# A change to a kernel

A Trainium2 kernel in Tile for eight cores. Each change is traced through the code before it is run; then its result is given, and at the end why.

## The inputs

From the reference program:

~~~python
kernel_name = 'mk_xattn_ffn_d1_seqx_r4_ac5f2b'
~~~

The reference program's inputs, by name, type and shape, before any split over the cores:

~~~text
x: bfloat16 [128, 128, 256]
ctx_1024: bfloat16 [128, 128, 256]
L0_xattn_Wq: bfloat16 [256, 256]
L0_xattn_bq: bfloat16 [256]
L0_xattn_Wkv: bfloat16 [256, 512]
L0_xattn_bkv: bfloat16 [512]
L0_xattn_Wo: bfloat16 [256, 256]
L0_xattn_bo: bfloat16 [256]
L0_ffn_w_router: bfloat16 [256]
L0_ffn_w_block: bfloat16 [256, 256]
~~~

## The kernel

This version passes the check below.

~~~python
import concourse.bass as bass
import concourse.tile as tile
from concourse import mybir
from concourse.libnrt import ArmIdentity
from concourse.kernels.custom_comms.operand import get_peer_info
BF = mybir.dt.bfloat16
FH = mybir.dt.float16
F32 = mybir.dt.float32
ACTF = mybir.ActivationFunctionType
ALU = mybir.AluOpType
AX = mybir.AxisListType
ET = mybir.EngineType
NB = 16
GROUPS = [2, 2, 4, 4, 4]
SENDS = [4, 4, 2, 2, 2, 2]
def input_shard_spec():
    return {}
def kernel(tc, ins, outs):
    nc = tc.nc
    x, ctx = ins["x"], ins["ctx_1024"]
    out = outs[0]
    const = tc.alloc_tile_pool(name="const", bufs=1)
    big = tc.alloc_tile_pool(name="big", bufs=1)
    work = tc.alloc_tile_pool(name="work", bufs=2)
    small = tc.alloc_tile_pool(name="small", bufs=4)
    ps_s = tc.alloc_tile_pool(name="ps_s", bufs=2, space=bass.MemoryType.PSUM)
    ps_a = tc.alloc_tile_pool(name="ps_a", bufs=4, space=bass.MemoryType.PSUM)
    pid_x = nc.sync.partition_id()
    pid_c = nc.scalar.partition_id()
    x_sb = big.tile([128, NB, 256], BF, name="x_sb")
    c_sb = big.tile([128, NB, 256], BF, name="c_sb")
    wq = const.tile([128, 2, 256], BF, name="wq")
    wkv = const.tile([128, 2, 512], BF, name="wkv")
    wo = const.tile([128, 2, 256], BF, name="wo")
    wb = const.tile([128, 2, 256], BF, name="wb")
    bk16 = const.tile([128, 2], BF, name="bk16")
    bv0 = const.tile([128, 256], BF, name="bv0")
    bo_bc = const.tile([128, 256], BF, name="bo_bc")
    w16 = const.tile([128, 2], BF, name="w16")
    def load_w(eng, t, name):
        eng.dma_start(out=t[:], in_=ins[name][:, :].rearrange("(k p) n -> p k n", p=128))
    starts = [sum(GROUPS[:i]) for i in range(len(GROUPS))]
    def load_x(eng, dst, src, g):
        s = slice(starts[g], starts[g] + GROUPS[g])
        p = pid_x if eng is nc.sync else pid_c
        eng.dma_start(out=dst[:, s, :],
                      in_=src[bass.ds(p * NB + starts[g], GROUPS[g]), :, :].rearrange("b t e -> t b e"))
    load_x(nc.sync, x_sb, x, 0)
    load_x(nc.scalar, c_sb, ctx, 0)
    load_w(nc.sync, wq, "L0_xattn_Wq")
    load_w(nc.scalar, wkv, "L0_xattn_Wkv")
    nc.scalar.dma_start(out=bk16[:], in_=ins["L0_xattn_bkv"][0:256].rearrange("(m p) -> p m", p=128))
    nc.vector.memset(bv0[:], 0.0)
    nc.scalar.dma_start(out=bv0[0:1, :], in_=ins["L0_xattn_bkv"][256:512].rearrange("(o n) -> o n", o=1))
    nc.sync.dma_start(out=bo_bc[:], in_=ins["L0_xattn_bo"][:].rearrange("(o n) -> o n", o=1).to_broadcast([128, 256]))
    load_w(nc.sync, wo, "L0_xattn_Wo")
    load_x(nc.sync, x_sb, x, 1)
    load_x(nc.scalar, c_sb, ctx, 1)
    nc.sync.dma_start(out=w16[:], in_=ins["L0_ffn_w_router"][:].rearrange("(k p) -> p k", p=128))
    for g in range(2, len(GROUPS)):
        load_x(nc.sync, x_sb, x, g)
        load_x(nc.sync, c_sb, ctx, g)
    load_w(nc.sync, wb, "L0_ffn_w_block")
    ms = tc.manual_schedule(engines={ET.DVE, ET.Pool, ET.PE, ET.Activation})
    ms.__enter__()
    idf = const.tile([128, 128], F32, name="idf")
    idb = const.tile([128, 128], BF, name="idb")
    idh = const.tile([128, 128], FH, name="idh")
    msk = const.tile([128, 2], F32, name="msk")
    ones0 = const.tile([128, 128], BF, name="ones0")
    half = const.tile([128, 4], F32, name="half")
    nc.gpsimd.memset(idf[:], 0.0)
    nc.gpsimd.affine_select(out=idf[:], in_=idf[:], compare_op=ALU.not_equal, fill=1.0, base=0,
                            pattern=[[-1, 128]], channel_multiplier=1)
    nc.vector.memset(half[:], -0.5)
    nc.vector.memset(ones0[:], 0.0)
    nc.vector.memset(ones0[0:1, :], 1.0)
    nc.vector.tensor_copy(idb[:], idf[:])
    nc.vector.tensor_copy(idh[:], idf[:])
    idv = idf[:].rearrange("p (r a d) -> p a r d", r=4, a=2, d=16)
    for a in range(2):
        nc.vector.tensor_reduce(msk[:, a:a + 1], idv[:, a], axis=AX.XY, op=ALU.add)
    bk = const.tile([128, 2], F32, name="bk")
    wsel = const.tile([128, 2, 15], FH, name="wsel")
    wbc = const.tile([128, 2, 256], FH, name="wbc")
    avg = const.tile([128, 128], BF, name="avg")
    nc.gpsimd.memset(wsel[:], 0.0)
    nc.gpsimd.memset(avg[:], 1.0 / 256.0)
    vps = []
    for i in range(3):
        t = const.tile([128, 8, 2, 32], BF, name=f"vpad{i}")
        nc.gpsimd.memset(t[:], 0.0)
        vps.append(t)
    def centre():
        pw = ps_a.tile([128, 256], F32, name="pw", tag="a")
        for k in range(2):
            nc.tensor.matmul(pw[:], lhsT=avg[:], rhs=wb[:, k, :], start=(k == 0), stop=(k == 1))
        for k in range(2):
            nc.vector.tensor_tensor(wbc[:, k, :], wb[:, k, :], pw[:], ALU.subtract)
        pr = ps_a.tile([128, 2], F32, name="pr", tag="a")
        for k in range(2):
            nc.tensor.matmul(pr[:, k:k + 1], lhsT=avg[:], rhs=w16[:, 0:1], start=True, stop=False)
            nc.tensor.matmul(pr[:, k:k + 1], lhsT=avg[:], rhs=w16[:, 1:2], start=False, stop=True)
        dw = small.tile([128, 2], F32, name="dw")
        nc.vector.tensor_tensor(dw[:], w16[:], pr[:], ALU.subtract)
        nc.vector.tensor_scalar(wsel[:, :, 7], dw[:], -64.0, None, ALU.mult)
    x1_all = big.tile([128, NB, 256], FH, name="x1_all")
    xT_all = big.tile([128, NB, 2, 128], FH, name="xT_all")
    xb_all = big.tile([128, NB, 256], FH, name="xb_all")
    out_sb = big.tile([128, NB, 256], BF, name="out_sb")
    every = big.tile([128, 8, NB, 256], BF, name="every")
    mv2 = big.tile([128, NB, 2], F32, name="mv2")
    rstd2 = big.tile([128, NB], F32, name="rstd2")
    sm_all = big.tile([128, NB, 16], F32, name="sm_all")
    qk = {}
    st_ = {}
    exps = {}
    exd = {}
    pvd = {}
    pod = {}
    first_exp_after = {}
    def nosync(inst, prev):
        tc.add_manual_dep(inst.ins, prev.ins.name, mybir.DependencyInfo(mybir.DependencyClass.NoSync, mybir.DependencyReason.DATA),
                          reason="activation table order")
    def raw(i):
        return getattr(i, "inst", i)
    def a_ln(g, part=None):
        b0, n = starts[g], GROUPS[g]
        if part == 1:
            return a_xn(g)
        mv = small.tile([128, 4, 2], F32, name="mv")
        for i in range(n):
            st = small.tile([128, 6], F32, name="st")
            e = nc.vector.bn_stats(st[:], x_sb[:, b0 + i, :])
            if exps:
                nosync(e, exps[max(exps)])
            nc.vector.bn_aggr(mv[:, i, :], st[:])
        ve = small.tile([128, 4], F32, name="ve")
        nc.vector.tensor_scalar(ve[:, 0:n], mv[:, 0:n, 1], 1e-5, None, ALU.add)
        rstd = small.tile([128, 4], F32, name="rstd")
        nc.gpsimd.tensor_tensor(rstd[:, 0:n], ve[:, 0:n], half[:, 0:n], ALU.pow)
        st_[g] = (mv, rstd)
        if part is None:
            a_xn(g)
    def a_xn(g):
        b0, n = starts[g], GROUPS[g]
        mv, rstd = st_[g]
        nmr = small.tile([128, 4], F32, name="nmr")
        nc.vector.scalar_tensor_tensor(nmr[:, 0:n], mv[:, 0:n, 0], -1.0, rstd[:, 0:n], ALU.mult, ALU.mult)
        xn = work.tile([128, 4, 256], FH, name="xn", bufs=3)
        for i in range(n):
            eng = nc.vector if g <= 1 else nc.gpsimd
            eng.tensor_scalar(xn[:, i, :], x_sb[:, b0 + i, :], rstd[:, i:i + 1], nmr[:, i:i + 1], ALU.mult, ALU.add)
        st_[g] = xn
    def a_tr(g, part=None):
        b0, n = starts[g], GROUPS[g]
        if part != 1:
            xn = st_[g]
            pt = ps_a.tile([128, 2, 4, 128], FH, name="pt", tag="a")
            for k in range(2):
                for i in range(n):
                    nc.tensor.transpose(pt[:, k, i, :], xn[:, i, k * 128:(k + 1) * 128], idh[:])
            xnT = work.tile([128, 2, 4, 128], FH, name="xnT")
            nc.vector.tensor_copy(xnT[:, :, 0:n, :], pt[:, :, 0:n, :])
            st_[g, "x"] = xnT
        if part != 0:
            pc = ps_a.tile([128, 2, 4, 128], BF, name="pc", tag="a")
            for k in range(2):
                for i in range(n):
                    nc.tensor.transpose(pc[:, k, i, :], c_sb[:, b0 + i, k * 128:(k + 1) * 128], idb[:])
            cT = work.tile([128, 2, 4, 128], BF, name="cT", bufs=3)
            nc.vector.tensor_copy(cT[:, :, 0:n, :], pc[:, :, 0:n, :])
            st_[g, "c"] = cT
    def a_qk(g, part=None):
        n = GROUPS[g]
        if part != 1:
            qT = work.tile([128, 2, 4, 128], FH, name="qT", bufs=3)
        if part != 0:
            kT = work.tile([128, 2, 4, 128], FH, name="kT")
        for z in range(2):
            if part == 1 - z or part is None:
                w, rhs = (wkv, wq)[z], st_[g, "cx"[z]]
                for m in range(2):
                    p = ps_a.tile([128, 4, 128], F32, name="pp", tag="a")
                    for k in range(2):
                        nc.tensor.matmul(p[:, 0:n, :], lhsT=w[:, k, m * 128:(m + 1) * 128], rhs=rhs[:, k, 0:n, :],
                                         start=(k == 0), stop=(k == 1))
                    if z == 1:
                        nc.scalar.copy(qT[:, m, 0:n, :], p[:, 0:n, :])
                    else:
                        nc.scalar.activation(kT[:, m, 0:n, :], p[:, 0:n, :], ACTF.Identity, bias=bk[:, m:m + 1])
        if part != 0:
            kE = []
            for a in range(2):
                t = work.tile([128, 2, 4, 128], FH, name=f"kE{a}", bufs=3)
                eng = nc.vector if g <= 1 else nc.gpsimd
                eng.tensor_scalar(t[:, :, 0:n, :], kT[:, :, 0:n, :], msk[:, a:a + 1], 0.0, ALU.mult, ALU.add)
                kE.append(t)
            st_[g, "k"] = kE
        if part != 1:
            for i in range(n):
                qk[starts[g] + i] = (i, st_[g, "c"], qT, st_[g, "k"])
    state = {"gelu_last": None}
    def s_scores(b):
        i, cT, qT, kE = qk[b]
        ex = work.tile([128, 4, 2, 2, 128], BF, name="ex", bufs=4)
        for u in range(2):
            sc = ps_s.tile([128, 2, 2, 2, 128], F32, name="sc", tag="sc")
            for m in range(2):
                for a in range(2):
                    for rl in range(2):
                        r = 2 * u + rl
                        nc.tensor.matmul(sc[:, rl, m, a, :], lhsT=kE[a][32 * r:32 * r + 32, m, i, :],
                                         rhs=qT[32 * r:32 * r + 32, m, i, :], start=True, stop=True,
                                         tile_position=(32 * r, 0))
            e = nc.scalar.activation(ex[:, 2 * u:2 * u + 2], sc[:], ACTF.Exp, scale=0.25)
            if state["gelu_last"] is not None:
                nosync(e, state["gelu_last"])
                state["gelu_last"] = None
            exps[b] = e
        exd[b] = ex
    def s_v(b):
        i, cT, qT, kE = qk[b]
        pv = ps_a.tile([128, 256], F32, name="pv", tag="a")
        nc.tensor.matmul(pv[:], lhsT=ones0[:], rhs=bv0[:], start=True, stop=False)
        for k in range(2):
            nc.tensor.matmul(pv[:], lhsT=cT[:, k, i, :], rhs=wkv[:, k, 256:512], start=False, stop=(k == 1))
        return pv
    def s_sums(b):
        ex = exd[b]
        exf = ex[:].rearrange("p r m a q -> p (r m a) q")
        pm = ps_a.tile([128, 16, 8], F32, name="pm", tag="a")
        nq = 128
        for lv in range(1 + b % 2):
            nq //= 2
            t1 = work.tile([128, 16, nq], BF, name=f"t{lv}")
            nc.vector.tensor_tensor(t1[:], exf[:, :, 0:nq], exf[:, :, nq:2 * nq], ALU.add)
            exf = t1[:]
        for j in range(nq // 8):
            nc.tensor.matmul(pm[:], lhsT=idb[:], rhs=exf[:, :, 8 * j:8 * j + 8], start=(j == 0), stop=(j == nq // 8 - 1))
        sm = sm_all[:, b, :]
        nc.vector.tensor_reduce(sm, pm[:], axis=AX.X, op=ALU.add)
        rec = small.tile([128, 2, 4, 2], F32, name="rec")
        nc.vector.reciprocal(rec[:], sm.rearrange("p (r m a) -> p m r a", r=4, m=2))
        pv = s_v(b)
        vp = vps[b % 3]
        vv = bass.AP(tensor=vp[:].tensor, offset=vp[:].offset, ap=[vp[:].ap[0], [64, 8], [48, 2], [1, 16]])
        nc.vector.tensor_tensor(vv, pv[:].rearrange("p (g a d) -> p g a d", g=8, a=2),
                                rec[:].rearrange("p m r a -> p (m r) a").unsqueeze(3).to_broadcast([128, 8, 2, 16]),
                                ALU.mult)
    def s_xb(b):
        e = nc.gpsimd.tensor_tensor(xb_all[:, b, :], x_sb[:, b, :], bo_bc[:], ALU.add)
        nosync(e, exps[max(exps)])
    def s_av(b):
        ex = exd[b]
        vp = vps[b % 3]
        po = ps_a.tile([128, 2, 128], F32, name="po", tag="a")
        for m in range(2):
            for a in range(2):
                for r in range(4):
                    nc.tensor.matmul(po[32 * r:32 * r + 32, m, :], lhsT=vp[:, m * 4 + r, a, :],
                                     rhs=ex[:, r, m, a, :], start=(a == 0), stop=(a == 1),
                                     tile_position=(0, 32 * r))
        oT = work.tile([128, 2, 128], FH, name="oT")
        nc.scalar.copy(oT[:], po[:])
        pod[b] = oT
    def s_x1(b):
        oT = pod[b]
        p1 = ps_a.tile([128, 256], F32, name="p1", tag="a")
        nc.tensor.matmul(p1[:], lhsT=idh[:], rhs=xb_all[:, b, :], start=True, stop=False)
        for m in range(2):
            nc.tensor.matmul(p1[:], lhsT=oT[:, m, :], rhs=wo[:, m, :], start=False, stop=(m == 1))
        nc.scalar.copy(x1_all[:, b, :], p1[:])
        st = small.tile([128, 6], F32, name="st2")
        nc.vector.bn_stats(st[:], x1_all[:, b, :])
        nc.vector.bn_aggr(mv2[:, b, :], st[:])
    def s_xt(b):
        pz = ps_a.tile([128, 2, 128], FH, name="pz", tag="a")
        for k in range(2):
            nc.tensor.transpose(pz[:, k, :], x1_all[:, b, k * 128:(k + 1) * 128], idh[:])
        nc.vector.tensor_copy(xT_all[:, b], pz[:])
    def s_rstd(b0, n):
        ve = small.tile([128, 4], F32, name="ve2")
        nc.vector.tensor_scalar(ve[:, 0:n], mv2[:, b0:b0 + n, 1], 1e-5, None, ALU.add)
        nc.gpsimd.tensor_tensor(rstd2[:, b0:b0 + n], ve[:, 0:n], half[:, 0:n], ALU.pow)
    def topk(b0, n, pool):
        if pool is ps_s:
            buf = pool.tile([128, 2, 512], F32, name="tk", tag="sc")
            pR, pS = buf[0:8, 0, 0:128], buf[0:8, 1, 0:128]
        else:
            buf = pool.tile([8, 2, 128], F32, name="tk", tag="a")
            pR, pS = buf[:, 0, :], buf[:, 1, :]
        nc.tensor.matmul(pR[0:n], lhsT=rstd2[:, b0:b0 + n], rhs=idf[:], start=True, stop=True)
        for i in range(n):
            for k in range(2):
                nc.tensor.matmul(pS, lhsT=wsel[:, k, 7 - i:15 - i], rhs=xT_all[:, b0 + i, k, :],
                                 start=(i == 0 and k == 0), stop=(i == n - 1 and k == 1))
        rT = small.tile([8, 128], F32, name="rT")
        nc.vector.tensor_copy(rT[0:n], pR[0:n])
        ns = small.tile([8, 128], F32, name="ns")
        nc.vector.tensor_tensor(ns[0:n], pS[0:n], rT[0:n], ALU.mult)
        cur = ns
        for it in range(4):
            m8 = small.tile([8, 8], F32, name="m8")
            nc.vector.max(m8[0:n], cur[0:n])
            if it < 3:
                nx = small.tile([8, 128], F32, name="nx")
                nc.vector.match_replace(nx[0:n], m8[0:n], cur[0:n], -3.0e38)
                cur = nx
        sel = small.tile([8, 128], BF, name="sel")
        nc.vector.tensor_scalar(sel[0:n], ns[0:n], m8[0:n, 7:8], None, ALU.is_lt)
        return sel
    def topk2(b0, n, sel, pool):
        if pool is ps_s:
            pM = pool.tile([128, 2, 512], F32, name="pM", tag="sc")[:, 0, 0:8]
        else:
            pM = pool.tile([128, 8], F32, name="pM", tag="a")[:]
        nc.tensor.matmul(pM[:, 0:n], lhsT=sel[0:n, :], rhs=idb[0:n, 0:n], start=True, stop=True)
        rs = rstd2[:, b0:b0 + n]
        gs = small.tile([128, 8], F32, name="gs")
        nc.vector.tensor_tensor(gs[:, 0:n], pM[:, 0:n], rs, ALU.mult)
        us = small.tile([128, 8], F32, name="us")
        nc.vector.tensor_tensor(us[:, 0:n], rs, gs[:, 0:n], ALU.subtract)
        al = small.tile([128, 8], F32, name="al")
        nc.vector.tensor_scalar(al[:, 0:n], us[:, 0:n], 1.0, None, ALU.add)
        be = small.tile([128, 8], F32, name="be")
        nc.vector.scalar_tensor_tensor(be[:, 0:n], us[:, 0:n], -1.0, mv2[:, b0:b0 + n, 0], ALU.mult, ALU.mult)
        return gs, al, be
    def ffn(b0, j0, n, gs, al, be, after):
        last = None
        for j in range(j0, j0 + n, 2):
            buf = ps_s.tile([128, 2, 512], F32, name="ph", tag="sc")
            for i in range(j, j + 2):
                b = b0 + i
                ph = buf[:, i - j, 0:256]
                for k in range(2):
                    nc.tensor.matmul(ph, lhsT=xT_all[:, b, k, :], rhs=wbc[:, k, :], start=(k == 0), stop=(k == 1))
                gl = work.tile([128, 256], BF, name="gl")
                last = nc.scalar.activation(gl[:], ph, ACTF.Gelu_apprx_tanh, scale=gs[:, i:i + 1])
                nosync(last, after)
                y = work.tile([128, 256], BF, name="y")
                nc.gpsimd.tensor_scalar(y[:], x1_all[:, b, :], al[:, i:i + 1], be[:, i:i + 1], ALU.mult, ALU.add)
                nc.vector.tensor_tensor(out_sb[:, b, :], gl[:], y[:], ALU.add)
        return last
    arms = {ArmIdentity(k, n=128).logical: ArmIdentity(k, n=128) for k in range(128)}
    def route(logical):
        return get_peer_info(arms[logical].pa, arms[logical - logical % 8].pa)
    def exchange(pi, b0, n):
        recv = cc.sems[pi]
        for arm in tc.SwitchCoreId([ET.Pool], n=128):
            r = arm.logical % 8
            if r:
                pr = route(arm.logical)
                cc.remote_dma(every[:, r, b0:b0 + n, :], out_sb[:, b0:b0 + n, :], remote_sem=recv,
                              pid=pr.peer_pid, routing_id=pr.peer_routing_id, dma_engine_mask=pr.peer_dma_mask)
            else:
                if pi == 0:
                    cc.wait_entry_barrier(synchronizes=[every[:]])
                tot = sum(bin(route(arm.logical + j).peer_dma_mask).count("1") for j in range(1, 8))
                cc.wait_inc(recv, tot, acquire=[every[:, :, b0:b0 + n, :]])
        for arm in tc.SwitchCoreId([ET.SP], n=128):
            if arm.logical % 8 == 0:
                nc.sync.dma_start(out=out[b0:b0 + n, :, :].rearrange("b t e -> t b e"), in_=out_sb[:, b0:b0 + n, :])
                for r in range(1, 8):
                    nc.sync.dma_start(out=out[r * NB + b0:r * NB + b0 + n, :, :].rearrange("b t e -> t b e"),
                                      in_=every[:, r, b0:b0 + n, :])
    ms.__exit__(None, None, None)
    sstart = [sum(SENDS[:i]) for i in range(len(SENDS))]
    with tc.collective(replica_groups=[list(range(8))], shared_outs=[every[:]], sems=len(SENDS)) as cc:
        with tc.manual_schedule(engines={ET.DVE, ET.Pool, ET.PE, ET.Activation}):
            a_ln(0, 0)
            a_tr(0, 1)
            a_ln(0, 1)
            nc.vector.tensor_copy(bk[:], bk16[:])
            a_qk(0, 1)
            a_tr(0, 0)
            a_qk(0, 0)
            a_ln(1)
            a_tr(1, 1)
            a_tr(1, 0)
            a_qk(1)
        todo = {}
        for g in range(2, len(GROUPS)):
            p0 = starts[g]
            todo.setdefault(max(0, p0 - 8), []).append((a_ln, g))
            todo.setdefault(max(1, p0 - 3), []).append((a_tr, g))
            todo.setdefault(max(1, p0 - 2), []).append((a_qk, g))
        def send(pi):
            exchange(pi, sstart[pi], SENDS[pi])
        for t in range(NB + 4):
            if t == 13:
                state["gelu_last"] = ffn(0, 0, 8, *sel0, exps[12])
                send(0)
                send(1)
            if t < NB:
                s_scores(t)
            if t == NB:
                pre = nc.scalar.preload_act_table_set('gelu_apprx_tanh_and_others')
                nosync(pre, exps[NB - 1])
            if t == 3:
                centre()
            if 0 <= t - 4 < NB:
                s_xt(t - 4)
            if 0 <= t - 3 < NB:
                s_x1(t - 3)
            for f, g in todo.get(t, ()):
                f(g)
            if 0 <= t - 1 < NB:
                s_sums(t - 1)
            if 0 <= t - 2 < NB:
                s_av(t - 2)
                s_xb(t - 2)
            if t == 11:
                s_rstd(0, 4)
                s_rstd(4, 4)
                sel0 = topk(0, 8, ps_a)
            if t == 12:
                sel0 = topk2(0, 8, sel0, ps_a)
            if t == 15:
                s_rstd(8, 4)
                sel1 = topk(8, 4, ps_s)
            if t == 16:
                sel1 = topk2(8, 4, sel1, ps_s)
                ffn(8, 0, 2, *sel1, exps[NB - 1])
                send(2)
            if t == 17:
                ffn(8, 2, 2, *sel1, exps[NB - 1])
                send(3)
            if t == 19:
                s_rstd(12, 4)
                sel2 = topk(12, 4, ps_s)
                sel2 = topk2(12, 4, sel2, ps_s)
                ffn(12, 0, 2, *sel2, exps[NB - 1])
                send(4)
                ffn(12, 2, 2, *sel2, exps[NB - 1])
                send(5)
    for p in (ps_a, ps_s, small, work, big, const):
        p.release()
~~~

## The check

Each version is built for the chip and then run in the instruction-level simulator with its race detector on. The run must end, and the outputs must be finite and agree with the reference within bounds. A version can fail by a data race, a semaphore race, a deadlock, NaN or inf, wrong values, a read of memory that it has not written, or a refusal by the build. The simulator fills memory that was never written with NaN and refuses most reads of bytes that still belong to an earlier tile. Tile gives a tile its slot at its first write; tiles of one tag take their slots in the order in which the code first writes them, while other ready work may be reordered; a deadlock over slots is found when the kernel is built.

## Change 1, to the kernel above

~~~diff
--- before.py
+++ after.py
@@ -44,9 +44,10 @@
         s = slice(starts[g], starts[g] + GROUPS[g])
         p = pid_x if eng is nc.sync else pid_c
         eng.dma_start(out=dst[:, s, :],
-                      in_=src[bass.ds(p * NB + starts[g], GROUPS[g]), :, :].rearrange("b t e -> t b e"))
+                      in_=src[:, :, :].rearrange("(i r) t e -> r t i e", r=8)[bass.ds(p, 1), :, s, :])
     load_x(nc.sync, x_sb, x, 0)
     load_x(nc.scalar, c_sb, ctx, 0)
+    nc.scalar.preload_act_table_set('exp_and_others')
     load_w(nc.sync, wq, "L0_xattn_Wq")
     load_w(nc.scalar, wkv, "L0_xattn_Wkv")
     nc.scalar.dma_start(out=bk16[:], in_=ins["L0_xattn_bkv"][0:256].rearrange("(m p) -> p m", p=128))
@@ -72,6 +73,11 @@
     nc.gpsimd.memset(idf[:], 0.0)
     nc.gpsimd.affine_select(out=idf[:], in_=idf[:], compare_op=ALU.not_equal, fill=1.0, base=0,
                             pattern=[[-1, 128]], channel_multiplier=1)
+    warm = const.tile([128, 512], BF, name="warm")
+    nc.vector.memset(warm[:], 0.0)
+    wps = ps_s.tile([128, 2, 512], F32, name="wps", tag="sc")
+    for i in range(9):
+        nc.tensor.matmul(wps[:, i % 2, :], lhsT=warm[:, 0:128], rhs=warm[:], start=True, stop=True)
     nc.vector.memset(half[:], -0.5)
     nc.vector.memset(ones0[:], 0.0)
     nc.vector.memset(ones0[0:1, :], 1.0)
@@ -107,8 +113,7 @@
     x1_all = big.tile([128, NB, 256], FH, name="x1_all")
     xT_all = big.tile([128, NB, 2, 128], FH, name="xT_all")
     xb_all = big.tile([128, NB, 256], FH, name="xb_all")
-    out_sb = big.tile([128, NB, 256], BF, name="out_sb")
-    every = big.tile([128, 8, NB, 256], BF, name="every")
+    every = big.tile([128, NB, 8, 256], BF, name="every")
     mv2 = big.tile([128, NB, 2], F32, name="mv2")
     rstd2 = big.tile([128, NB], F32, name="rstd2")
     sm_all = big.tile([128, NB, 16], F32, name="sm_all")
@@ -129,12 +134,13 @@
         if part == 1:
             return a_xn(g)
         mv = small.tile([128, 4, 2], F32, name="mv")
+        st = small.tile([128, 4, 6], F32, name="st")
         for i in range(n):
-            st = small.tile([128, 6], F32, name="st")
-            e = nc.vector.bn_stats(st[:], x_sb[:, b0 + i, :])
+            e = nc.vector.bn_stats(st[:, i, :], x_sb[:, b0 + i, :])
             if exps:
                 nosync(e, exps[max(exps)])
-            nc.vector.bn_aggr(mv[:, i, :], st[:])
+        for i in range(n):
+            nc.vector.bn_aggr(mv[:, i, :], st[:, i, :])
         ve = small.tile([128, 4], F32, name="ve")
         nc.vector.tensor_scalar(ve[:, 0:n], mv[:, 0:n, 1], 1e-5, None, ALU.add)
         rstd = small.tile([128, 4], F32, name="rstd")
@@ -193,7 +199,7 @@
             kE = []
             for a in range(2):
                 t = work.tile([128, 2, 4, 128], FH, name=f"kE{a}", bufs=3)
-                eng = nc.vector if g <= 1 else nc.gpsimd
+                eng = nc.vector if g <= 2 else nc.gpsimd
                 eng.tensor_scalar(t[:, :, 0:n, :], kT[:, :, 0:n, :], msk[:, a:a + 1], 0.0, ALU.mult, ALU.add)
                 kE.append(t)
             st_[g, "k"] = kE
@@ -317,30 +323,30 @@
             pM = pool.tile([128, 8], F32, name="pM", tag="a")[:]
         nc.tensor.matmul(pM[:, 0:n], lhsT=sel[0:n, :], rhs=idb[0:n, 0:n], start=True, stop=True)
         rs = rstd2[:, b0:b0 + n]
+        rs1 = small.tile([128, 8], F32, name="rs1")
+        nc.vector.tensor_scalar(rs1[:, 0:n], rs, 1.0, None, ALU.add)
         gs = small.tile([128, 8], F32, name="gs")
         nc.vector.tensor_tensor(gs[:, 0:n], pM[:, 0:n], rs, ALU.mult)
         us = small.tile([128, 8], F32, name="us")
-        nc.vector.tensor_tensor(us[:, 0:n], rs, gs[:, 0:n], ALU.subtract)
+        nc.vector.tensor_tensor(us[:, 0:n], gs[:, 0:n], rs, ALU.subtract)
         al = small.tile([128, 8], F32, name="al")
-        nc.vector.tensor_scalar(al[:, 0:n], us[:, 0:n], 1.0, None, ALU.add)
+        nc.vector.scalar_tensor_tensor(al[:, 0:n], gs[:, 0:n], -1.0, rs1[:, 0:n], ALU.mult, ALU.add)
         be = small.tile([128, 8], F32, name="be")
-        nc.vector.scalar_tensor_tensor(be[:, 0:n], us[:, 0:n], -1.0, mv2[:, b0:b0 + n, 0], ALU.mult, ALU.mult)
+        nc.vector.tensor_tensor(be[:, 0:n], us[:, 0:n], mv2[:, b0:b0 + n, 0], ALU.mult)
         return gs, al, be
-    def ffn(b0, j0, n, gs, al, be, after):
+    def ffn(b0, j0, n, gs, al, be, after, ey=None, eo=None):
         last = None
-        for j in range(j0, j0 + n, 2):
-            buf = ps_s.tile([128, 2, 512], F32, name="ph", tag="sc")
-            for i in range(j, j + 2):
-                b = b0 + i
-                ph = buf[:, i - j, 0:256]
-                for k in range(2):
-                    nc.tensor.matmul(ph, lhsT=xT_all[:, b, k, :], rhs=wbc[:, k, :], start=(k == 0), stop=(k == 1))
-                gl = work.tile([128, 256], BF, name="gl")
-                last = nc.scalar.activation(gl[:], ph, ACTF.Gelu_apprx_tanh, scale=gs[:, i:i + 1])
-                nosync(last, after)
-                y = work.tile([128, 256], BF, name="y")
-                nc.gpsimd.tensor_scalar(y[:], x1_all[:, b, :], al[:, i:i + 1], be[:, i:i + 1], ALU.mult, ALU.add)
-                nc.vector.tensor_tensor(out_sb[:, b, :], gl[:], y[:], ALU.add)
+        for j in range(j0, j0 + n):
+            b = b0 + j
+            ph = ps_s.tile([128, 2, 512], F32, name="ph", tag="sc")
+            for k in range(2):
+                nc.tensor.matmul(ph[:, 0, 0:256], lhsT=xT_all[:, b, k, :], rhs=wbc[:, k, :], start=(k == 0), stop=(k == 1))
+            gl = work.tile([128, 256], BF, name="gl", bufs=4)
+            last = nc.scalar.activation(gl[:], ph[:, 0, 0:256], ACTF.Gelu_apprx_tanh, scale=gs[:, j:j + 1])
+            nosync(last, after)
+            y = work.tile([128, 256], BF, name="y", bufs=4)
+            (ey or nc.gpsimd).tensor_scalar(y[:], x1_all[:, b, :], al[:, j:j + 1], be[:, j:j + 1], ALU.mult, ALU.add)
+            (eo or nc.vector).tensor_tensor(every[:, b, 0, :], gl[:], y[:], ALU.add)
         return last
     arms = {ArmIdentity(k, n=128).logical: ArmIdentity(k, n=128) for k in range(128)}
     def route(logical):
@@ -351,63 +357,63 @@
             r = arm.logical % 8
             if r:
                 pr = route(arm.logical)
-                cc.remote_dma(every[:, r, b0:b0 + n, :], out_sb[:, b0:b0 + n, :], remote_sem=recv,
+                cc.remote_dma(every[:, b0:b0 + n, r, :], every[:, b0:b0 + n, 0, :], remote_sem=recv,
                               pid=pr.peer_pid, routing_id=pr.peer_routing_id, dma_engine_mask=pr.peer_dma_mask)
             else:
                 if pi == 0:
                     cc.wait_entry_barrier(synchronizes=[every[:]])
                 tot = sum(bin(route(arm.logical + j).peer_dma_mask).count("1") for j in range(1, 8))
-                cc.wait_inc(recv, tot, acquire=[every[:, :, b0:b0 + n, :]])
+                cc.wait_inc(recv, tot, acquire=[every[:, b0:b0 + n, 1:8, :]])
         for arm in tc.SwitchCoreId([ET.SP], n=128):
             if arm.logical % 8 == 0:
-                nc.sync.dma_start(out=out[b0:b0 + n, :, :].rearrange("b t e -> t b e"), in_=out_sb[:, b0:b0 + n, :])
-                for r in range(1, 8):
-                    nc.sync.dma_start(out=out[r * NB + b0:r * NB + b0 + n, :, :].rearrange("b t e -> t b e"),
-                                      in_=every[:, r, b0:b0 + n, :])
-    ms.__exit__(None, None, None)
+                nc.sync.dma_start(out=out[8 * b0:8 * (b0 + n), :, :].rearrange("b t e -> t b e"),
+                                  in_=every[:, b0:b0 + n, :, :].rearrange("p b r e -> p (b r) e"))
     sstart = [sum(SENDS[:i]) for i in range(len(SENDS))]
     with tc.collective(replica_groups=[list(range(8))], shared_outs=[every[:]], sems=len(SENDS)) as cc:
-        with tc.manual_schedule(engines={ET.DVE, ET.Pool, ET.PE, ET.Activation}):
-            a_ln(0, 0)
-            a_tr(0, 1)
-            a_ln(0, 1)
-            nc.vector.tensor_copy(bk[:], bk16[:])
-            a_qk(0, 1)
-            a_tr(0, 0)
-            a_qk(0, 0)
-            a_ln(1)
-            a_tr(1, 1)
-            a_tr(1, 0)
-            a_qk(1)
+        a_ln(0, 0)
+        a_xn(0)
+        a_tr(0, 1)
+        a_tr(0, 0)
+        nc.vector.tensor_copy(bk[:], bk16[:])
+        a_ln(1, 0)
+        a_qk(0, 1)
+        a_qk(0, 0)
+        a_xn(1)
+        s_scores(0)
+        a_tr(1, 1)
+        a_tr(1, 0)
+        a_ln(2, 0)
+        a_qk(1, 1)
+        a_qk(1, 0)
+        s_scores(1)
+        a_xn(2)
+        ms.__exit__(None, None, None)
         todo = {}
         for g in range(2, len(GROUPS)):
             p0 = starts[g]
-            todo.setdefault(max(0, p0 - 8), []).append((a_ln, g))
+            if g > 2:
+                todo.setdefault(max(2, p0 - 8), []).append((a_ln, g))
             todo.setdefault(max(1, p0 - 3), []).append((a_tr, g))
             todo.setdefault(max(1, p0 - 2), []).append((a_qk, g))
         def send(pi):
             exchange(pi, sstart[pi], SENDS[pi])
-        for t in range(NB + 4):
-            if t == 13:
-                state["gelu_last"] = ffn(0, 0, 8, *sel0, exps[12])
+        for t in range(1, NB):
+            if t == 14:
+                state["gelu_last"] = ffn(0, 0, 8, *sel0, exps[13])
                 send(0)
                 send(1)
-            if t < NB:
+            if t > 1:
                 s_scores(t)
-            if t == NB:
-                pre = nc.scalar.preload_act_table_set('gelu_apprx_tanh_and_others')
-                nosync(pre, exps[NB - 1])
             if t == 3:
                 centre()
-            if 0 <= t - 4 < NB:
+            if t >= 4:
                 s_xt(t - 4)
-            if 0 <= t - 3 < NB:
+            if t >= 3:
                 s_x1(t - 3)
             for f, g in todo.get(t, ()):
                 f(g)
-            if 0 <= t - 1 < NB:
-                s_sums(t - 1)
-            if 0 <= t - 2 < NB:
+            s_sums(t - 1)
+            if t >= 2:
                 s_av(t - 2)
                 s_xb(t - 2)
             if t == 11:
@@ -417,22 +423,34 @@
             if t == 12:
                 sel0 = topk2(0, 8, sel0, ps_a)
             if t == 15:
+                s_xb(14)
+                s_xb(15)
                 s_rstd(8, 4)
                 sel1 = topk(8, 4, ps_s)
-            if t == 16:
-                sel1 = topk2(8, 4, sel1, ps_s)
-                ffn(8, 0, 2, *sel1, exps[NB - 1])
-                send(2)
-            if t == 17:
-                ffn(8, 2, 2, *sel1, exps[NB - 1])
-                send(3)
-            if t == 19:
-                s_rstd(12, 4)
-                sel2 = topk(12, 4, ps_s)
-                sel2 = topk2(12, 4, sel2, ps_s)
-                ffn(12, 0, 2, *sel2, exps[NB - 1])
-                send(4)
-                ffn(12, 2, 2, *sel2, exps[NB - 1])
-                send(5)
+        last = exps[NB - 1]
+        with tc.manual_schedule(engines={ET.DVE, ET.Pool, ET.PE, ET.Activation}):
+            nc.scalar.preload_act_table_set('gelu_apprx_tanh_and_others')
+            s_xt(12)
+            s_x1(13)
+            s_sums(15)
+            s_av(14)
+            s_xt(13)
+            s_av(15)
+            s_x1(14)
+            sel1 = topk2(8, 4, sel1, ps_s)
+            ffn(8, 0, 2, *sel1, last, eo=nc.gpsimd)
+            send(2)
+            s_xt(14)
+            s_x1(15)
+            s_xt(15)
+            s_rstd(12, 4)
+            ffn(8, 2, 2, *sel1, last, eo=nc.gpsimd)
+            send(3)
+            sel2 = topk(12, 4, ps_a)
+            sel2 = topk2(12, 4, sel2, ps_a)
+            ffn(12, 0, 2, *sel2, last, ey=nc.vector)
+            send(4)
+            ffn(12, 2, 2, *sel2, last)
+            send(5)
     for p in (ps_a, ps_s, small, work, big, const):
         p.release()
~~~

### Trace

1. The hunks in order.
- `load_x`: new source index, block `8*i + p`, a 4-D source against a 3-D destination.
- `preload_act_table_set('exp_and_others')` on ScalarE.
- `warm` (1 KiB/partition) and `wps` (tag "sc"), nine matmuls.
- `out_sb` removed; `every` becomes `[128, NB, 8, 256]`.
- `a_ln`: one `st` of `[128,4,6]`.
- `kE` on VectorE for g = 2.
- `topk2`: new `rs1`, signs of `us` and `be`.
- `ffn`: one `ph` per block; `gl` and `y` with bufs 4; engines by argument; writes `every[:, b, 0, :]`.
- `exchange`: slot 0 is the source, slot r the destination, acquire `1:8`, one output DMA.
- Prologue order, late `ms.__exit__`, loop 1..15, manual tail.

2. Input and output index. `"(i r) t e -> r t i e", r=8` with `bass.ds(p, 1)` and `s` gives core p the blocks 8i+p. For p = 7, i = 15 this is 127, the last of 128 blocks. The output writes rows `8*b0:8*(b0+n)` from `(b r)`, so local block b of core r goes to 8b+r. For b0=14, n=2 the rows are 112..127, from 16 (b r) pairs. The maps agree. The source is `[1,128,n,256]` and the destination `[128,n,256]`: equal element counts and the same order apart from a leading one. Whether the DMA builder takes the extra unit dim is not printed; a residual risk.

3. PSUM space. "sc" tiles are 2×512×4 = 4096 B, two banks, two slots: four banks. "a" has four slots of one bank: eight in all, unchanged. `wps` is 4096 B too. Its matmuls read `warm` after `nc.vector.memset(warm[:], 0.0)`; each has `start=True` and nobody reads the result. Its last accessor is the ninth matmul, so the slot frees without waiting on a later instruction. SBUF loses 8 KiB with `out_sb` and gains 1 KiB for `warm` and 2 KiB for `gl` and `y`, plus small tiles.

4. Prologue under program order. Does any engine wait for a later one of its own instructions? Tag "a": pc0, pt0, pp, pp (kT0), pp, pp (qT0), pc1, pt1, then four for group 1. The third pair reuses the slots of pc0 and pt0, whose readers are DVE copies issued before `kE0`. pc1 and pt1 reuse kT0's slots, freed by ScalarE activations in order. "sc": wps, then two for `s_scores(0)`, two for `s_scores(1)`; each is freed by its Exp. `a_ln(2, 0)` has a NoSync edge to `exps[0]`; that Exp needs `kE0` and `qT0`, both from DVE or ScalarE work earlier than those `bn_stats`. No cycle. `bk` is copied before `a_qk(0, 1)` uses it, and `a_xn(1)` sets `st_[1]` before `a_tr(1, 0)` reads it.

5. Coverage. Loop t = 1..15: `s_scores` 2..15 (0 and 1 in the prologue), `s_sums` 0..14, `s_av` 0..13, `s_x1` 0..12, `s_xt` 0..11, `s_xb` 0..13 plus 14 and 15. Tail: `s_sums(15)`, `s_av` 14 and 15, `s_x1` 13, 14, 15, `s_xt` 12..15. Nothing is missing. Group 2: `a_ln` and `a_xn` in the prologue, `a_tr` at 1, `a_qk` at 2, scores at 4. Group 3 starts at 2, 5, 6; group 4 at 4, 9, 10, with scores at 12. `topk(8,4)` at t = 15 needs xT of 11, traced earlier in that trip, and statistics of 11 from t = 14.

6. Gelu block at t = 14. Eight `ph` tiles, then sc of 14 and 15. Each `ph` is freed by its gelu, which needs `gs` from t = 12 and follows `exps[13]`. Exp 14 follows the last gelu. The edges all run forward.

7. Tail slots. Tag "a": pz12, p1(13), pm15, pv15, po14, pz13, po15, p1(14), pz14, p1(15), pz15, tk, pM. po14 waits for pz12's DVE copy, first in the DVE list; pz13 waits for p1(13)'s ScalarE copy; po15 waits for pm15's reduce; p1(14) for pv15's multiply; pz14 for po14's copy. All are earlier in their queues. `oT`, two buffers: oT15 needs `s_x1(13)`, traced before it. `vps[0]` rewritten by `s_sums(15)` was read last by `s_av(12)`. `ph` in "sc" follows pM, freed by the `gs` multiply ahead of the gelus. Closed.

8. Pool in the tail: y8, add8, y9, add9, send(2), pow, y10 and so on. Can core 0's `wait_inc` block a peer? Peers need only the entry barrier, awaited by core 0 in send(0); later sends need nothing from core 0. `eo=nc.gpsimd` reads `gl` and `y` in SBUF and writes SBUF; the Trainium skill's PSUM page bars GpSimd from PSUM only, and no operand lies there. `ph` is read by ScalarE.

9. `every` now has a local writer. Core 0 writes `[:, b, 0, :]`; peers write `[:, b, r, :]` with r = 1..7: disjoint bytes. The acquire of `1:8` covers the remote part; slot 0 read by the SP DMA is a tracked local write. Both `b0` ranges match. `synchronizes=[every[:]]` can only add order against local slot-0 writes. On peers, the source slot 0 is written by `ffn` before `remote_dma` reads it. The DMA page warns that only the full completion count means data landed; `tot` sums the same masks as before, and the wait precedes the output DMA. One semaphore per send remains: six.

10. Arithmetic. New `us` = gs − rs; `al` = −gs + rs + 1 equals the old 1 + rs − gs; `be` = (gs − rs)·mean equals the old −(rs − gs)·mean. `rs1` is written before its use.

11. The context order: `ms` is entered before `tc.collective` and exited inside it, and sends 2..5 sit in a manual block with `SwitchCoreId`. The builder's handling is not printed. The removed NoSync on the gelu preload bears on table placement; the Trainium skill says the back end places a load before any activation that needs one.

12. Forecast: no fault follows from the printed lines. The riskiest new access is the single output DMA over slots 0..7, closed by `acquire=[every[:, b0:b0+n, 1:8, :]]` and the tracked slot-0 write. The residue is a build refusal over the 4-D load or the overlapping contexts. A pass is expected.

Verdict before the run: it passes the check (chance of passing: 71 in 100).

### Result

The version was refused by the build.

~~~text
AssertionError: expected contiguous dims after the partition dim: ap=[[32768, 128], [2048, 4], [1, 256]]
~~~

## Trying a fix

The message lists one operand with 128 partitions of 32768 elements, then 4 rows of 256 elements that lie 2048 apart, and asks for contiguous dims after the partition. With `every` as `[128, NB, 8, 256]`, a partition holds 16 * 8 * 256 = 32768 elements and consecutive blocks of one slot lie 8 * 256 = 2048 apart. SENDS[0] is 4, so both operands of the first `cc.remote_dma`, `every[:, b0:b0 + n, r, :]` and `every[:, b0:b0 + n, 0, :]`, have this form. The new layout set it off. A repair must make each slot's blocks adjacent. Putting the slot dimension first does so without more remote DMAs, so `tot` stays right. The output then goes block by block, eight slots each, which keeps each DMA at three dimensions.

~~~diff
--- before.py
+++ after.py
@@ -114,5 +114,5 @@
     xT_all = big.tile([128, NB, 2, 128], FH, name="xT_all")
     xb_all = big.tile([128, NB, 256], FH, name="xb_all")
-    every = big.tile([128, NB, 8, 256], BF, name="every")
+    every = big.tile([128, 8, NB, 256], BF, name="every")
     mv2 = big.tile([128, NB, 2], F32, name="mv2")
     rstd2 = big.tile([128, NB], F32, name="rstd2")
@@ -347,5 +347,5 @@
             y = work.tile([128, 256], BF, name="y", bufs=4)
             (ey or nc.gpsimd).tensor_scalar(y[:], x1_all[:, b, :], al[:, j:j + 1], be[:, j:j + 1], ALU.mult, ALU.add)
-            (eo or nc.vector).tensor_tensor(every[:, b, 0, :], gl[:], y[:], ALU.add)
+            (eo or nc.vector).tensor_tensor(every[:, 0, b, :], gl[:], y[:], ALU.add)
         return last
     arms = {ArmIdentity(k, n=128).logical: ArmIdentity(k, n=128) for k in range(128)}
@@ -358,5 +358,5 @@
             if r:
                 pr = route(arm.logical)
-                cc.remote_dma(every[:, b0:b0 + n, r, :], every[:, b0:b0 + n, 0, :], remote_sem=recv,
+                cc.remote_dma(every[:, r, b0:b0 + n, :], every[:, 0, b0:b0 + n, :], remote_sem=recv,
                               pid=pr.peer_pid, routing_id=pr.peer_routing_id, dma_engine_mask=pr.peer_dma_mask)
             else:
@@ -364,9 +364,10 @@
                     cc.wait_entry_barrier(synchronizes=[every[:]])
                 tot = sum(bin(route(arm.logical + j).peer_dma_mask).count("1") for j in range(1, 8))
-                cc.wait_inc(recv, tot, acquire=[every[:, b0:b0 + n, 1:8, :]])
+                cc.wait_inc(recv, tot, acquire=[every[:, 1:8, b0:b0 + n, :]])
         for arm in tc.SwitchCoreId([ET.SP], n=128):
             if arm.logical % 8 == 0:
-                nc.sync.dma_start(out=out[8 * b0:8 * (b0 + n), :, :].rearrange("b t e -> t b e"),
-                                  in_=every[:, b0:b0 + n, :, :].rearrange("p b r e -> p (b r) e"))
+                for b in range(b0, b0 + n):
+                    nc.sync.dma_start(out=out[8 * b:8 * b + 8, :, :].rearrange("r t e -> t r e"),
+                                      in_=every[:, :, b, :])
     sstart = [sum(SENDS[:i]) for i in range(len(SENDS))]
     with tc.collective(replica_groups=[list(range(8))], shared_outs=[every[:]], sems=len(SENDS)) as cc:
~~~

Each remote operand becomes one run of n * 256 elements per partition, and the number of remote DMAs and their counts stay as they were. Rows 8b to 8b+7 receive slots 0 to 7 of block b, so the interleaved output map holds, and `every` keeps its size. The remaining risk lies in what the refusal hid: the manual block around the core switches, slot order in the new tail, and local writes to slot 0 of the shared tile. Chance of passing: 76 in 100.

The patched version passed the check.

The run confirms that slot-first storage removes the refusal, and that the 4-D load and the overlapping contexts build; nothing ran on a chip. It is a cure. It gives up the single output DMA per send for `n` DMAs, two or four. "A repair must make each slot's blocks adjacent" is too strong: one `remote_dma` per block, with `tot` multiplied by `n`, is another place to mend, untested here.

## Why change 1 failed

The deciding rule is stated by the message: behind the partition, the dimensions of an SBUF operand of `remote_dma` must be contiguous. Before the change it was met by `every[:, r, b0:b0 + n, :]` and `out_sb[:, b0:b0 + n, :]`, in which the step from block to block equals the length of a block's run.

On a chip. The build refuses this version, so no program exists and nothing reaches a chip.

The trace in hindsight. Step 9 is where the check was missing, though its finding on ownership holds. It set `[:, b, 0, :]` against `[:, b, r, :]`, found "disjoint bytes" and went on to order and counts; the access patterns of the two `remote_dma` operands were not formed. The lost contiguity was visible in the diff, though the rule is stated only by the message.

Steps 2 and 12 put residual risk on the 4-D load. Its DMAs are traced before the first send, and the patched version builds with that load unchanged. Step 12 also called the output DMA the riskiest access, but its `(b r)` view was contiguous. Its forecast of a pass was false.

Step 8 treats `wait_inc` as able to hold core 0; by default it executes nothing, and later accesses to the acquired buffers wait. The conclusion there stands.

To carry over. When a shared buffer's dimensions are reordered, write out the steps of each `remote_dma` operand: if an inner index is fixed to one slot while an outer one spans several blocks, the bytes after the partition are no longer one contiguous run, which this build refuses.
